# A change to a kernel

A Trainium2 kernel in raw Bass for eight cores. Each change is traced through the code before it is run; then its result is given, and at the end why.

## The inputs

The reference program's inputs, by name, type and shape, before any split over the cores:

~~~text
x: float32 [16, 512, 384]
adj: float32 [16, 512, 512]
L0_gnn_Wq: float32 [384, 384]
L0_gnn_Wk: float32 [384, 384]
L0_gnn_Wv: float32 [384, 384]
L0_gnn_bv: float32 [384]
L0_gnn_Wo: float32 [384, 384]
L0_gnn_bo: float32 [384]
L1_gnn_Wq: float32 [384, 384]
L1_gnn_bq: float32 [384]
L1_gnn_Wk: float32 [384, 384]
L1_gnn_bk: float32 [384]
L1_gnn_Wv: float32 [384, 384]
L1_gnn_bv: float32 [384]
L1_gnn_beta: float32 []
~~~

## The kernel

This version passes the check below. Parts that the changes do not touch are left out, as marked.

~~~python
from contextlib import ExitStack
from concourse import mybir
F32 = mybir.dt.float32
F32R = mybir.dt.float32r
ALU = mybir.AluOpType
ACT = mybir.ActivationFunctionType
P = 128
CORES = 8
ALL_GRAPHS = 16
B = ALL_GRAPHS // CORES
N, D, H = 512, 384, 12
HD = D // H
GH = P // HD
G = H // GH
C = N // P
HALF = N // 2
BLOCKS = 2 * G
PAIRS = GH * BLOCKS
SLOTS_OF_UNIT = 2 * PAIRS
STACK = 3 * HD
AHEAD = 2
HELD = AHEAD + 1
RING = 3
SBANKS, TBANKS = 2, 3
MASKED = -9000000000000000.0
LN_EPS = 1e-5
BIG = 3.0e38
DMA = 16
PIECES = 9
FIRST_PIECES, SECOND_PIECES = 3, 6
ONE = 2
PARTS = {"x": 1, "q": 1, "k": 2, "v": 2, "n": 1, "w": 1, "r": 1}
FIRST_STEPS = [("q", 0), ("k", 0), ("v", 0), ("v", 1), ("v", 2), ("v", 3), 0, 1, 2, 3, ("q", 1), ("k", 1)]
SCHEDULES = {
# ... lines 35 to 49 left out
        ("q", "next", 1, 39), ("v", "next", 3, 42), ("k", "next", 1, 45)],
    (1, 1): [
        ("n", "post", 0, 7), ("n", "post", 1, 8), ("n", "post", 2, 9), ("n", "post", 3, 11),
        ("q", "own", 2, 14), ("k", "own", 2, 16), ("n", "own", 0, 46), ("n", "own", 1, 46)],
}
ON_DVE = {
    (0, 0): (2, 5, 7, 14, 20, 23, 27, 29, 35, 36, 42, 43),
    (0, 1): (2, 3, 13, 16, 21, 25, 28, 31, 32, 39, 46),
    (1, 0): (1, 3, 6, 7, 10, 12, 17, 22, 27, 28, 31, 32, 38, 39, 44, 45),
    (1, 1): (4, 7, 14, 17, 22, 26, 30, 31, 33, 35, 36, 39, 40, 43, 44, 45),
}
SPLIT_ATTENDED = (12, 13, 14)
BIAS_SLOTS = (37, 39, 43, 46)
NORM_SLOT = (21, 14)
NORMED_SLOT = (23, 24)
WEIGH_AT = (1, 3, 4, 4)
O_COPY_AT = 6
UNITS = tuple(ON_DVE)
class Unit:
    def __init__(self, layer, graph):
        self.layer, self.graph = layer, graph
    def before(self):
        return Unit(self.layer, self.graph - 1) if self.graph or not self.layer else Unit(0, B - 1)
LAST = Unit(1, B - 1)
class Signal:
    def __init__(self, sem, layer0=1, layer1=None):
        self.sem = sem
        self.per = (layer0, layer0 if layer1 is None else layer1)
    def at(self, unit, count):
        return unit.graph * self.per[unit.layer] + unit.layer * B * self.per[0] + count
    def begun(self, unit, count):
        return self.at(unit, count) > 0
def is_last(unit):
    return unit.layer == LAST.layer and unit.graph == LAST.graph
def bank(jobs, n):
    return (len(jobs) - n) % 2
def place(p):
    block = p // GH
    return block, block // 2, block % 2, p % GH
def two_layer_graph_attention(nc, x, x_turned, adj, wq0, wk0, wv0, bv0, wo0, bo0,
                              wq1, bq1, wk1, bk1, wv1, bv1, beta, out):
    with ExitStack() as ctx:
        def sb(name, shape, dt=F32):
            return ctx.enter_context(nc.sbuf_tensor(name, [P] + shape, dt))
        def signal(name, layer0=1, layer1=None):
            return Signal(ctx.enter_context(nc.semaphore(name)), layer0, layer1)
        ident = sb("ident", [P])
        raw = sb("raw", [G * D])
        adj_raw = raw[:, 0:2 * N].rearrange("p (c n) -> p c n", c=2)
# ... lines 99 to 118 left out
        qk = sb("qk", [4, N], F32R)
        q_lo, q_hi, k_hi, k_lo = (qk[:, i, :] for i in range(4))
        stack = sb("stack", [H, 2, N], F32R)
        v_sb = sb("v_sb", [G, C, P])
        minus_s = sb("minus_s", [HELD, 2, N])
        probs = minus_s
        probsT = sb("probsT", [2, GH, C, HALF])
        minus_max = sb("minus_max", [RING, 2, GH])
        sums = sb("sums", [RING, 2, GH])
        live_row = sb("live_row", [C, H])
        rinv = sb("rinv", [C, H])
        oT = sb("oT", [G, N])
        stats = sb("stats", [C, 6])
# ... lines 132 to 134 left out
        ps_s = ctx.enter_context(nc.psum_tensor("ps_s", [P, SBANKS, N], F32))
        ps_t = ctx.enter_context(nc.psum_tensor("ps_t", [P, TBANKS, C, P], F32))
        ps_o = ctx.enter_context(nc.psum_tensor("ps_o", [P, N], F32))
        ps_jobs = ctx.enter_context(nc.psum_tensor("ps_jobs", [P, 2, N], F32))
# ... lines 139 to 149 left out
        xin_loaded = [signal(f"xin_loaded{i}") for i in range(B)]
        raw_loaded = signal("raw_loaded", 2 * DMA)
        stacked = [signal(f"stacked{h}", 3 * DMA) for h in range(H)]
        scored = signal("scored", 2 * PAIRS)
        maxed = signal("maxed", 2 * PAIRS)
        expd = signal("expd", 2 * PAIRS)
        turned = signal("turned", 2 * PAIRS)
        turned_out_act, turned_out_dve = signal("turned_out_act"), signal("turned_out_dve")
        o_ready, o_out = signal("o_ready", BLOCKS), signal("o_out", BLOCKS)
        inverting = signal("inverting", 3 * BLOCKS, 0)
        inverted = signal("inverted", BLOCKS)
        spread_out = signal("spread_out", G, 0)
        bias_masked = signal("bias_masked", 0, C)
# ... lines 163 to 179 left out
        def nodes(t, unit):
            return t[unit.graph].rearrange("(c p) d -> p c d", p=P)
        def features(t):
            return t.rearrange("(t p) n -> p t n", p=P)
        def wide(tile):
            return tile.rearrange("p (t n) -> p t n", t=G)
        first_raw = probsT[:].rearrange("p b h c q -> p (b h c q)")
        xT_raw = wide(first_raw[:, 0:G * N])
        v_raw = wide(first_raw[:, G * N:G * N + G * D])
        xT_next_raw = wide(scratch[:].rearrange("p c d -> p (c d)"))
        q_raw = wide(x_rows[:, 1].rearrange("p c d -> p (c d)")[:, 0:G * D])
        k_raw = wide(oT[:].rearrange("p g n -> p (g n)")[:, 0:G * D])
        one, rest, every = slice(0, P), slice(P, D), slice(0, D)
        q_scale = (float(D) ** -0.5, float(HD) ** -0.5)
        pieces = [(wq0, 0, one, q_raw, q_scale[0]), (wk0, 1, one, k_raw, 1.0), (wv0, 2, every, v_raw, 1.0),
                  (wq0, 0, rest, q_raw, q_scale[0]), (wk0, 1, rest, k_raw, 1.0), (wo0, None, every, q_raw, 1.0),
                  (wv1, 2, every, wide(raw[:]), 1.0), (wq1, 0, every, wide(raw[:]), q_scale[1]),
                  (wk1, 1, every, wide(raw[:]), 1.0)]
        def parts_of(i):
            _, m, columns, landed, factor = pieces[i]
            hi, lo = (wo_hi[:], wo_lo[:]) if m is None else (w_hi[:, m], w_lo[:, m])
            return hi[:, :, columns], lo[:, :, columns], landed[:, :, columns], factor
        def units(body):
            body(Unit(0, 0), None, Unit(0, 1))
            body(Unit(0, 1), Unit(0, 0), Unit(1, 0))
            body(Unit(1, 0), Unit(0, 1), Unit(1, 1))
            body(Unit(1, 1), Unit(1, 0), None)
        def jobs_in(slot, own, post, nxt):
            jobs = SCHEDULES[own.layer, own.graph]
            whose_unit = {"own": own, "post": post, "next": nxt}
            return [(kind, whose_unit[whose], i, slot - start, bank(jobs, n))
                    for n, (kind, whose, i, start) in enumerate(jobs) if start <= slot < start + PARTS[kind]]
        def jobs_done(slot, own, post, nxt):
            return [(kind, unit, i, b) for kind, unit, i, part, b in jobs_in(slot, own, post, nxt)
                    if part == PARTS[kind] - 1]
        def first_steps():
            jobs = [step for step in FIRST_STEPS if step not in range(2 * AHEAD)]
            return [step if step in range(2 * AHEAD) else (step[0], Unit(0, 0), step[1], bank(jobs, jobs.index(step)))
                    for step in FIRST_STEPS]
        def last_jobs():
            return [("n", LAST, i, i % 2) for i in range(C // 2, C)]
        def coming(slot, own, nxt):
            unit, t = (own, slot + 2 * AHEAD) if slot + 2 * AHEAD < SLOTS_OF_UNIT \
                else (nxt, slot + 2 * AHEAD - SLOTS_OF_UNIT)
            return None if unit is None else (unit, t // 2, t % 2)
        def copied_by_dve(unit, slot):
            return slot in ON_DVE[unit.layer, unit.graph]
        def turned_out(unit, t):
            place_in_order = UNITS.index((unit.layer, unit.graph))
            if t < 0:
                place_in_order, t = place_in_order - 1, t + SLOTS_OF_UNIT
            if place_in_order < 0:
                return None
            on_dve = [slot in ON_DVE[u] for u in UNITS[:place_in_order + 1] for slot in range(SLOTS_OF_UNIT)]
            on_dve = on_dve[:place_in_order * SLOTS_OF_UNIT + t + 1]
            return (turned_out_dve.sem, sum(on_dve)) if on_dve[-1] else (turned_out_act.sem, on_dve.count(False))
        block = ctx.enter_context(nc.Block())
        @block.sync
        def _(sp):
            def load_weight(i):
                source, _, columns, landed, _ = pieces[i]
                sp.dma_start(landed[:, :, columns], features(source)[:, :, columns]).then_inc(w_loaded[i].sem, DMA)
            def load_raw_weight(i):
                if i > SECOND_PIECES:
                    sp.wait_ge(w_pool_out.sem, i - FIRST_PIECES)
                load_weight(i)
            def load_adj(unit, half):
                if bias_out.begun(unit, 2 * half):
                    sp.wait_ge(bias_out.sem, bias_out.at(unit, 2 * half))
                sp.dma_start(adj_raw, nodes(adj, unit)[:, 2 * half:2 * half + 2, :]).then_inc(raw_loaded.sem, DMA)
            def load_xin(graph):
                sp.dma_start(x_rows[:, graph], nodes(x, Unit(0, graph))).then_inc(xin_loaded[graph].sem, DMA)
            def store(unit):
                for c in range(C):
                    sp.wait_ge(normed.sem, normed.at(unit, c + 1))
                    sp.dma_start(out[unit.graph, P * c:P * c + P], x_rows[:, unit.graph, c]).then_inc(stored.sem, DMA)
            def stack_group(unit, g):
                sp.wait_ge(job_out["q"].sem, job_out["q"].at(unit, g + 1))
                sp.wait_ge(job_out["k"].sem, job_out["k"].at(unit, g + 1))
                for h in range(GH):
                    for row, (first, step) in enumerate(((1, 1), (0, 2), (1, 2))):
                        sp.dma_start(stack[HD * row:HD * row + HD, GH * g + h].bitcast(F32),
                                     qk[HD * h:HD * h + HD, first:first + step + 1:step, :].bitcast(F32))\
                            .then_inc(stacked[GH * g + h].sem, DMA)
            def unit(own, post, nxt):
                starting = post is None
                switching = nxt is not None and nxt.layer != own.layer
                if switching:
                    sp.wait_ge(bias_out.sem, bias_out.at(own, C))
                    load_raw_weight(6)
                stack_group(own, 1)
                if starting:
                    sp.wait_ge(w_pool_out.sem, 1)
                    load_weight(5)
                    sp.wait_ge(v_placed.sem, v_placed.at(own, G))
                    sp.dma_start(xT_next_raw, features(x_turned[1])).then_inc(xT_next_loaded.sem, DMA)
                if switching:
                    load_raw_weight(7)
                elif nxt is not None:
                    load_adj(nxt, 0)
                stack_group(own, 2)
                if starting:
                    sp.wait_ge(w_pool_out.sem, 3)
                    load_xin(1)
                if switching:
                    load_raw_weight(8)
                if post is not None and post.layer:
                    store(post)
                if nxt is not None:
                    if switching:
                        sp.wait_ge(w_pool_out.sem, 6)
                        load_adj(nxt, 0)
                    stack_group(nxt, 0)
                    load_adj(nxt, 1)
            first = Unit(0, 0)
            load_weight(0)
            load_weight(1)
            for t in range(G):
                sp.dma_start(xT_raw[:, t], x_turned[0, P * t:P * t + P]).then_inc(xT_loaded[t].sem, DMA)
            for i in (2, 3, 4):
                load_weight(i)
            load_adj(first, 0)
            sp.dma_start(bv_row[:, 0, :], bv0.partition_broadcast(P)).then_inc(setup_loaded.sem, DMA)
            sp.dma_start(bv_row[:, 1, :], bv1.partition_broadcast(P)).then_inc(setup_loaded.sem, DMA)
            sp.dma_start(bo_row[:], bo0.partition_broadcast(P)).then_inc(setup_loaded.sem, DMA)
            sp.dma_start(beta_col[:], beta.partition_broadcast(P)).then_inc(setup_loaded.sem, DMA)
            sp.dma_start(bq_col[:], bq1.rearrange("(g p) -> p g", p=P),
                         allow_slow_non_contiguous=True).then_inc(setup_loaded.sem, DMA)
            sp.dma_start(bk_col[:], bk1.rearrange("(g p) -> p g", p=P),
                         allow_slow_non_contiguous=True).then_inc(setup_loaded.sem, DMA)
            stack_group(first, 0)
            load_adj(first, 1)
            load_xin(0)
            units(unit)
            store(LAST)
            sp.wait_ge(stored.sem, B * C * DMA)
        @block.gpsimd
        def _(pool):
            def factors(which, columns):
                return factor_col[:, which, None, None].to_broadcast([P, G, columns])
            def split_weight(i):
                hi, lo, landed, factor = parts_of(i)
                n = i - FIRST_PIECES
                pool.wait_ge(w_loaded[i].sem, DMA)
                if i >= SECOND_PIECES:
                    read_by = job_ready["vqk"[i - SECOND_PIECES]]
                    pool.wait_ge(read_by.sem, read_by.at(Unit(1, 0), 0))
                columns = hi.shape[2]
                if factor != 1.0:
# ... lines 329 to 334 left out
            def split_next_x(own):
                pool.wait_ge(xT_next_loaded.sem, DMA)
                pool.wait_ge(job_ready["k"].sem, job_ready["k"].at(own, G))
                for t in range(G):
# ... lines 339 to 344 left out
            def make_bias(unit, c):
# ... lines 346 to 349 left out
                if c % 2 == 0:
                    pool.wait_ge(raw_loaded.sem, raw_loaded.at(unit, DMA * (c // 2 + 1)))
                if unit.layer == 0:
                    pool.tensor_tensor(to, raw_rows, raw_rows, ALU.add).then_inc(bias_out.sem, 1)
                else:
                    pool.tensor_scalar(to, raw_rows, 0.0, MASKED, ALU.is_le, ALU.mult).then_inc(bias_masked.sem, 1)
            def att_lo_part(unit, g):
                pool.wait_ge(att_hi_out.sem, att_hi_out.at(unit, g + 1))
                pool.tensor_tensor(attT_lo[:, g, :], oT[:, g, :], attT_hi[:, g, :].bitcast(F32),
                                   ALU.subtract).then_inc(att_lo_out.sem, 1)
            def add_output_bias(unit):
                rows = x_rows[:, unit.graph]
                pool.wait_ge(xin_loaded[unit.graph].sem, DMA)
                pool.tensor_tensor(rows, rows, bo_row[:, None, :].to_broadcast([P, C, D]), ALU.add)\
                    .then_inc(bo_added.sem, 1)
# ... lines 365 to 370 left out
            def invert_deviation(unit, done, chunks):
                pool.wait_ge(var_out.sem, var_out.at(unit, done))
                pool.tensor_tensor(rstd[:, chunks], var_eps[:, chunks], pow_col[:, chunks], ALU.pow)\
                    .then_inc(rstd_out.sem, 1)
# ... lines 375 to 380 left out
            def place_values(unit, g):
                pool.wait_ge(job_out["v"].sem, job_out["v"].at(unit, C))
                before = unit.before()
                if o_ready.begun(before, 2 * g + 2):
                    pool.wait_ge(o_ready.sem, o_ready.at(before, 2 * g + 2))
                cols = slice(P * g, P * g + P)
                pool.tensor_tensor(v_sb[:, g], v_new[:, :, cols],
                                   bv_row[:, unit.layer, None, cols].to_broadcast([P, C, P]),
                                   ALU.add).then_inc(v_placed.sem, 1)
            def unit(own, post, nxt):
                switching = nxt is not None and nxt.layer != own.layer
                if post is None:
                    for c in range(2, C):
                        make_bias(own, c)
                    for g in range(2):
                        place_values(own, g)
                place_values(own, 2)
                if post is None:
                    split_weight(5)
                    add_output_bias(own)
                    split_next_x(own)
                elif post.layer == 0:
                    pool.wait_ge(v_placed.sem, v_placed.at(own, G))
                    for g in range(G):
                        spread_inverse(post, g)
                    if switching:
                        split_weight(6)
                    for g in range(G):
                        att_lo_part(post, g)
                    if switching:
                        split_weight(7)
                else:
                    add_residual(post, range(C))
                if post is not None:
                    invert_deviation(post, 1, slice(0, C))
                if switching:
                    pool.wait_ge(normed.sem, normed.at(post, C))
                    split_weight(8)
                    add_output_bias(own)
                if nxt is not None:
                    for c in range(C):
                        make_bias(nxt, c)
                    place_values(nxt, 0)
                    place_values(nxt, 1)
            pool.memset(ident[:], 0.0).then_inc(setup_pool.sem, 1)
            pool.memset(pow_col[:], -0.5).then_inc(setup_pool.sem, 1)
            for n, factor in enumerate((*q_scale, 1.0)):
# ... lines 428 to 434 left out
            split_weight(4)
            pool.wait_ge(setup_loaded.sem, 6 * DMA)
            pool.tensor_scalar(bq_col[:], bq_col[:], q_scale[1], None, ALU.mult).then_inc(setup_scaled.sem, 1)
            units(unit)
# ... lines 439 to 442 left out
        def _(pe):
# ... lines 444 to 450 left out
            def cols(tile, *at):
                lead, (a, b) = at[:-1], at[-1]
                return lambda t: tile[(slice(None), *lead, t, slice(a, b))]
# ... lines 454 to 465 left out
            def job(kind, unit, i, part, ps_job):
                of = PARTS[kind]
                w, xT = (w_hi, w_lo), (xT_hi, xT_lo)
                if kind == "x":
                    if i == 0:
                        pe.wait_ge(normed.sem, normed.at(Unit(0, unit.graph), C))
                    for c in range(C):
                        mm = pe.transpose(ps_job[:, P * c:P * c + P], x_rows[:, unit.graph, c, P * i:P * i + P],
                                          ident[:])
                elif kind in "qk":
                    m = "qk".index(kind)
                    if kind == "q" and i == unit.layer == unit.graph == 0:
                        mm = first_query_product(ps_job)
                    else:
                        pe.wait_ge(job_out["x"].sem, job_out["x"].at(unit, G))
                        if unit.layer or i:
                            pe.wait_ge(w_pool_out.sem, 5 + m if unit.layer else 1 + m)
                        else:
                            pe.wait_ge(first_lo_out.sem, 1 + m)
                        mm = products(ps_job, [cols(t, m, (P * i, P * i + P)) for t in w],
                                      [cols(t, (0, N)) for t in xT], part, of)
                elif kind == "v":
                    if i == 0 and part == 0:
                        pe.wait_ge(job_out["x"].sem, job_out["x"].at(unit, G))
                        weights_split, count = (w_pool_out, 4) if unit.layer else (first_lo_out, 3)
                        pe.wait_ge(weights_split.sem, count)
                    mm = products(ps_job[:, 0:D], [cols(t, (P * i, P * i + P)) for t in xT],
                                  [cols(t, 2, (0, D)) for t in w], part, of)
                elif kind == "n":
                    if i % 2 == 0:
                        pe.wait_ge(o_out.sem, o_out.at(unit, BLOCKS - 1 + i // 2))
                    for g in range(G):
                        mm = pe.transpose(ps_job[:, P * g:P * g + P], oT[:, g, P * i:P * i + P], ident[:])
                elif kind == "r":
                    pe.wait_ge(spread_out.sem, spread_out.at(unit, i + 1))
                    for c in range(C):
                        mm = pe.transpose(ps_job[:, P * c:P * c + P], spread[:, i, P * c:P * c + P], ident[:])
                elif kind == "w":
                    if i == 0:
                        pe.wait_ge(w_pool_out.sem, 3)
                        pe.wait_ge(att_lo_out.sem, att_lo_out.at(unit, G))
                    mm = products(ps_job[:, 0:D], [cols(t, (P * i, P * i + P)) for t in (attT_hi, attT_lo)],
                                  [cols(t, (0, D)) for t in (wo_hi, wo_lo)], part, of)
                if part == of - 1:
                    mm.then_inc(job_ready[kind].sem, 1)
            holder = {}
            def side_job(kind, unit, i, part, bank):
                if part == 0:
                    if bank in holder:
                        before, its_unit, n = holder[bank]
                        pe.wait_ge(job_out[before].sem, job_out[before].at(its_unit, n + 1))
                    holder[bank] = kind, unit, i
                job(kind, unit, i, part, ps_jobs[:, bank])
            def score(unit, p, c):
                _, g, half, h = place(p)
                head, t = GH * g + h, 2 * p + c
                if half == 0 and c == 0:
                    pe.wait_ge(stacked[head].sem, stacked[head].at(unit, 3 * DMA))
                if maxed.begun(unit, t - SBANKS + 1):
                    pe.wait_ge(maxed.sem, maxed.at(unit, t - SBANKS + 1))
                q0 = P * (2 * half + c)
                pe.matmul(ps_s[:, t % SBANKS, :], stack[0:STACK, head, 0, q0:q0 + P],
                          stack[0:STACK, head, 1, :], start=True, stop=True).then_inc(scored.sem, 1)
            def turn(unit, p, c):
                t = 2 * p + c
                out_of_bank = turned_out(unit, t - TBANKS)
                if out_of_bank is not None:
                    pe.wait_ge(*out_of_bank)
                pe.wait_ge(expd.sem, expd.at(unit, t + 1))
                for kc in range(C):
                    mm = pe.transpose(ps_t[:, t % TBANKS, kc, :], probs[:, p % HELD, c, P * kc:P * kc + P], ident[:])
                mm.then_inc(turned.sem, 1)
            def weigh_values(unit, b, kc):
                g, half = b // 2, b % 2
                if half == 0 and kc == 0:
                    pe.wait_ge(v_placed.sem, v_placed.at(unit, g + 1))
                if kc == 0:
                    end = 2 * GH * (b + 1)
                    for t in {copied_by_dve(unit, t): t for t in range(end - 2 * GH, end)}.values():
                        pe.wait_ge(*turned_out(unit, t))
                    if o_out.begun(unit, b):
                        pe.wait_ge(o_out.sem, o_out.at(unit, b))
                for h in range(GH):
                    mm = pe.matmul(ps_o[HD * h:HD * h + HD, HALF * half:HALF * half + HALF],
                                   v_sb[:, g, kc, HD * h:HD * h + HD], probsT[:, b % 2, h, kc, :],
                                   start=(kc == 0), stop=(kc == C - 1))
                if kc == C - 1:
                    mm.then_inc(o_ready.sem, 1)
            def unit(own, post, nxt):
                for slot in range(SLOTS_OF_UNIT):
                    scoring = coming(slot, own, nxt)
                    if scoring is not None:
                        score(*scoring)
                    turn(own, slot // 2, slot % 2)
                    for kc in [kc for kc, at in enumerate(WEIGH_AT) if at == slot % (2 * GH)]:
                        if slot > 2 * GH:
                            weigh_values(own, slot // (2 * GH) - 1, kc)
                        elif post is not None:
                            weigh_values(post, BLOCKS - 1, kc)
                    for todo in jobs_in(slot, own, post, nxt):
                        side_job(*todo)
            pe.wait_ge(setup_pool.sem, 6)
            for step in first_steps():
                if isinstance(step, int):
                    score(Unit(0, 0), step // 2, step % 2)
                else:
                    kind, its_unit, i, its_bank = step
                    for part in range(PARTS[kind]):
# ... lines 574 to 580 left out
        def _(act):
            def split_weight(i):
                hi, _, landed, factor = parts_of(i)
                act.wait_ge(w_loaded[i].sem, DMA)
                act.activation(hi, landed, ACT.Copy, scale=factor).then_inc(first_hi_out.sem, 1)
            def job(kind, unit, i, bank):
                if kind not in "xqkv":
                    return
                ps_job = ps_jobs[:, bank]
                act.wait_ge(job_ready[kind].sem, job_ready[kind].at(unit, i + 1))
                if kind == "v":
                    if i == 0 and v_placed.begun(unit, 0):
                        act.wait_ge(v_placed.sem, v_placed.at(unit, 0))
                        post = unit.before().before()
                        if post.layer:
                            act.wait_ge(summed.sem, summed.at(post, C))
                        elif post.graph >= 0:
                            act.wait_ge(job_ready["r"].sem, job_ready["r"].at(post, G))
                    act.activation(v_new[:, i, :], ps_job[:, 0:D], ACT.Copy).then_inc(job_out["v"].sem, 1)
                    return
                if kind in "qk":
                    before, g = (unit, i - 1) if i else (unit.before(), G - 1)
                    for head in range(GH * g, GH * g + GH):
                        if stacked[head].begun(before, 3 * DMA):
                            act.wait_ge(stacked[head].sem, stacked[head].at(before, 3 * DMA))
                to = {"x": xT_hi[:, i, :], "q": q_hi, "k": k_hi}[kind]
                if kind in "qk" and unit.layer:
                    col = (bq_col if kind == "q" else bk_col)[:, i:i + 1]
                    done = act.activation(to, ps_job, ACT.Identity, bias=col)
                else:
                    done = act.activation(to, ps_job, ACT.Copy)
                done.then_inc(job_hi[kind].sem, 1)
            def att_hi_part(unit, own, g):
                act.wait_ge(job_ready["k"].sem, job_ready["k"].at(own, G))
                act.wait_ge(job_out["r"].sem, job_out["r"].at(unit, g + 1))
                act.activation(attT_hi[:, g, :], oT[:, g, :], ACT.Copy).then_inc(att_hi_out.sem, 1)
            def exponentials(unit, p, c):
                b, _, _, h = place(p)
                if p % GH == 0 and c == 0:
                    if inverted.begun(unit, b - RING + 1):
                        act.wait_ge(inverted.sem, inverted.at(unit, b - RING + 1))
                act.wait_ge(maxed.sem, maxed.at(unit, 2 * p + c + 1))
                act.activation(probs[:, p % HELD, c, :], minus_s[:, p % HELD, c, :], ACT.Exp,
                               bias=minus_max[:, b % RING, c, h:h + 1], scale=-1.0,
                               accum_out=sums[:, b % RING, c, h:h + 1]).then_inc(expd.sem, 1)
            def turned_copy(unit, t):
                b, _, _, h = place(t // 2)
                c = t % 2
                if o_ready.begun(unit, b - 1):
                    act.wait_ge(o_ready.sem, o_ready.at(unit, b - 1))
                act.wait_ge(turned.sem, turned.at(unit, t + 1))
                act.activation(probsT[:, b % 2, h, :, P * c:P * c + P], ps_t[:, t % TBANKS],
                               ACT.Copy).then_inc(turned_out_act.sem, 1)
            def o_copy(unit, b):
                g, half = b // 2, b % 2
                before = unit.before()
                act.wait_ge(o_ready.sem, o_ready.at(unit, b + 1))
                if before.layer and g == 0:
                    act.wait_ge(job_ready["n"].sem, job_ready["n"].at(before, 2 * half + 2))
                elif not before.layer and half == 0 and att_lo_out.begun(before, g + 1):
                    act.wait_ge(att_lo_out.sem, att_lo_out.at(before, g + 1))
                cols = slice(HALF * half, HALF * half + HALF)
                act.activation(oT[:, g, cols], ps_o[:, cols], ACT.Copy).then_inc(o_out.sem, 1)
            def unit(own, post, nxt):
                for slot in range(SLOTS_OF_UNIT):
                    if slot:
                        for todo in jobs_done(slot - 1, own, post, nxt):
                            job(*todo)
                    if post is not None and post.layer == 0 and slot in SPLIT_ATTENDED:
                        att_hi_part(post, own, SPLIT_ATTENDED.index(slot))
                    if slot % (2 * GH) == O_COPY_AT:
                        if slot > 2 * GH:
                            o_copy(own, slot // (2 * GH) - 1)
                        elif post is not None:
                            o_copy(post, BLOCKS - 1)
                    if not copied_by_dve(own, slot):
                        turned_copy(own, slot)
                    scoring = coming(slot, own, nxt)
                    if scoring is not None:
                        exponentials(*scoring)
            split_weight(0)
            split_weight(1)
            for t in range(G):
                act.wait_ge(xT_loaded[t].sem, DMA)
                act.activation(xT_hi[:, t, :], xT_raw[:, t, :], ACT.Copy).then_inc(xT_first_hi.sem, 1)
            split_weight(2)
            for step in first_steps():
                if isinstance(step, int):
                    exponentials(Unit(0, 0), step // 2, step % 2)
                else:
                    job(*step)
            act.wait_ge(first_lo_out.sem, 3)
            act.wait_ge(w_pool_out.sem, 2)
            act.wait_ge(setup_scaled.sem, 1)
            units(unit)
            o_copy(LAST, BLOCKS - 1)
        @block.vector
        def _(dve):
            def carry_wait():
                dve.sem_inc(waits_carried.sem, 1)
# ... lines 681 to 685 left out
            def finish_bias(unit, c):
                dve.wait_ge(bias_masked.sem, bias_masked.at(unit, c + 1))
                dve.scalar_tensor_tensor(bias[:, c, :], adj_raw[:, c % 2, :], beta_col[:, 0:1], bias[:, c, :], ALU.mult,
                                         ALU.add).then_inc(bias_out.sem, 1)
            def maxima(unit, p, c):
                b, g, half, h = place(p)
                if h == 0 and g == 0:
                    dve.wait_ge(bias_out.sem, bias_out.at(unit, 2 * half + c + 1))
                dve.wait_ge(scored.sem, scored.at(unit, 2 * p + c + 1))
                carry_wait()
                dve.tensor_tensor_reduce(minus_s[:, p % HELD, c, :], ps_s[:, (2 * p + c) % SBANKS, :],
                                         bias[:, 2 * half + c, :], -1.0, BIG, ALU.add, ALU.min,
                                         minus_max[:, b % RING, c, h:h + 1]).then_inc(maxed.sem, 1)
            def invert(unit, b):
                g, half = b // 2, b % 2
                at = (slice(None), slice(2 * half, 2 * half + 2), slice(GH * g, GH * g + GH))
                dve.wait_ge(expd.sem, expd.at(unit, 2 * GH * (b + 1)))
                before = unit.before()
                if b == 0 and not before.layer and before.graph >= 0:
                    dve.wait_ge(spread_out.sem, spread_out.at(before, G))
                s, m = sums[:, b % RING], minus_max[:, b % RING]
                if unit.layer:
                    dve.reciprocal(rinv[at], s).then_inc(inverted.sem, 1)
                    return
                dve.reciprocal(rinv[at], s).then_inc(inverting.sem, 1)
                dve.tensor_scalar(live_row[at], s, float(N), None, ALU.is_equal).then_inc(inverting.sem, 1)
                dve.wait_ge(inverting.sem, inverting.at(unit, 3 * b + 2))
                dve.scalar_tensor_tensor(live_row[at], m, 0.0, live_row[at], ALU.is_equal,
                                         ALU.mult).then_inc(inverting.sem, 1)
                dve.wait_ge(inverting.sem, inverting.at(unit, 3 * b + 3))
                dve.tensor_scalar(live_row[at], live_row[at], -1.0, 1.0, ALU.mult, ALU.add)\
                    .then_inc(inverted.sem, 1)
            def turned_copy(unit, t):
                b, _, _, h = place(t // 2)
                c = t % 2
                if o_ready.begun(unit, b - 1):
                    dve.wait_ge(o_ready.sem, o_ready.at(unit, b - 1))
                dve.wait_ge(turned.sem, turned.at(unit, t + 1))
                dve.tensor_copy(probsT[:, b % 2, h, :, P * c:P * c + P],
                                ps_t[:, t % TBANKS]).then_inc(turned_out_dve.sem, 1)
            def row_stats(unit, c):
                dve.wait_ge(summed.sem, summed.at(unit, c + 1))
                dve.bn_stats(stats[:, c, :], x_rows[:, unit.graph, c, :]).then_inc(stats_out.sem, 1)
            def job(kind, unit, i, bank):
                if kind == "v":
                    return
                ps_job = ps_jobs[:, bank]
                if kind in job_hi:
                    dve.wait_ge(job_hi[kind].sem, job_hi[kind].at(unit, i + 1))
                    hi, lo = {"x": (xT_hi[:, i, :], xT_lo[:, i, :]), "q": (q_hi, q_lo), "k": (k_hi, k_lo)}[kind]
                    if kind in "qk" and unit.layer:
                        col = (bq_col if kind == "q" else bk_col)[:, i:i + 1]
                        done = dve.scalar_tensor_tensor(lo, ps_job, col, hi.bitcast(F32), ALU.add, ALU.subtract)
                    else:
                        done = dve.tensor_tensor(lo, ps_job, hi.bitcast(F32), ALU.subtract)
                    done.then_inc(job_out[kind].sem, 1)
                    return
                dve.wait_ge(job_ready[kind].sem, job_ready[kind].at(unit, i + 1))
                if kind == "n":
                    if i % 2 == 0:
                        dve.wait_ge(inverted.sem, inverted.at(unit, BLOCKS - 1 + i // 2))
                    if i == 0:
                        dve.wait_ge(v_placed.sem, v_placed.at(unit, G if is_last(unit) else 2 * G))
                    dve.tensor_tensor(out_rows[:, i, :].rearrange("p (h d) -> p h d", h=H),
                                      ps_job[:, 0:D].rearrange("p (h d) -> p h d", h=H),
                                      rinv[:, i, :, None].to_broadcast([P, H, HD]),
                                      ALU.mult).then_inc(job_out["n"].sem, 1)
                    if i and not is_last(unit):
                        row_stats(unit, i - 1)
                elif kind == "r":
                    if i == G - 1:
                        dve.wait_ge(o_out.sem, o_out.at(unit, BLOCKS))
                    dve.tensor_tensor(oT[:, i, :], ps_job, oT[:, i, :], ALU.mult).then_inc(job_out["r"].sem, 1)
                elif kind == "w":
                    if i == 0:
                        dve.wait_ge(bo_added.sem, bo_added.at(unit, 1))
                    rows = x_rows[:, unit.graph, i, :]
                    dve.tensor_tensor(rows, ps_job[:, 0:D], rows, ALU.add).then_inc(summed.sem, 1)
                    row_stats(unit, i)
            def layer_norm_mean(unit, first, end):
                dve.wait_ge(stats_out.sem, stats_out.at(unit, end))
                carry_wait()
                for c in range(first, end):
                    dve.bn_aggr(mean_var[:, c, :], stats[:, c, :]).then_inc(mean_out.sem, 1)
                dve.wait_ge(mean_out.sem, mean_out.at(unit, end))
                dve.tensor_scalar(var_eps[:, first:end], mean_var[:, first:end, 1], LN_EPS, None, ALU.add)\
                    .then_inc(var_out.sem, 1)
# ... lines 773 to 777 left out
            def add_last_residual(c):
                dve.wait_ge(job_out["n"].sem, job_out["n"].at(LAST, c + 1))
                dve.tensor_tensor(x_rows[:, LAST.graph, c, :], out_rows[:, c, :], x_rows[:, LAST.graph, c, :],
                                  ALU.add).then_inc(summed.sem, 1)
            def unit(own, post, nxt):
                for slot in range(SLOTS_OF_UNIT):
                    if slot % (2 * GH) == C:
                        if slot > 2 * GH:
                            invert(own, slot // (2 * GH) - 1)
                        elif post is not None:
                            invert(post, BLOCKS - 1)
                    scoring = coming(slot, own, nxt)
                    if scoring is not None:
                        maxima(*scoring)
                    if copied_by_dve(own, slot):
                        turned_copy(own, slot)
                    if slot:
                        for todo in jobs_done(slot - 1, own, post, nxt):
                            job(*todo)
                    if nxt is not None and nxt.layer and slot in BIAS_SLOTS:
                        finish_bias(nxt, BIAS_SLOTS.index(slot))
                    if post is not None:
                        if slot == NORM_SLOT[post.layer]:
                            if post.layer:
                                row_stats(post, C - 1)
                            layer_norm_mean(post, 0, C)
                        if 0 <= slot - NORMED_SLOT[post.layer] < C:
                            layer_norm(post, slot - NORMED_SLOT[post.layer])
# ... lines 806 to 811 left out
            split_weight(2)
            for step in first_steps():
                if isinstance(step, int):
                    maxima(Unit(0, 0), step // 2, step % 2)
                else:
                    job(*step)
            units(unit)
            invert(LAST, BLOCKS - 1)
            half = C // 2
            for c in range(half):
                row_stats(LAST, c)
            layer_norm_mean(LAST, 0, half)
            for c, todo in enumerate(last_jobs(), start=half):
                job(*todo)
                add_last_residual(c)
# ... lines 827 to 831 left out
_INS = ["x", "x_turned", "adj", "L0_gnn_Wq", "L0_gnn_Wk", "L0_gnn_Wv", "L0_gnn_bv", "L0_gnn_Wo", "L0_gnn_bo",
        "L1_gnn_Wq", "L1_gnn_bq", "L1_gnn_Wk", "L1_gnn_bk", "L1_gnn_Wv", "L1_gnn_bv", "L1_gnn_beta"]
_TRANSPOSED = ("L0_gnn_Wq", "L0_gnn_Wk", "L0_gnn_Wv", "L0_gnn_Wo")
_SPLIT = ("x", "x_turned", "adj")
def kernel(**inputs):
# ... lines 837 to 842 left out
    for name in _INS:
# ... lines 844 to 850 left out
        args.append(nc.dram_tensor(f"in_{name}_dram", shape, _mybir.dt.from_np(a.dtype), kind="ExternalInput").ap())
    o = nc.dram_tensor("out_0_dram", (B, N, D), F32, kind="ExternalOutput").ap()
# ... lines 853 to 856 left out
~~~

## The check

Each version is built for the chip and then run in the instruction-level simulator with its race detector on. The run must end, and the outputs must be finite and agree with the reference within bounds. A version can fail by a data race, a semaphore race, a deadlock, NaN or inf, wrong values, a read of memory that it has not written, or a refusal by the build. The simulator fills memory that was never written with NaN and refuses most reads of bytes that still belong to an earlier tile.

## Change 1, to the kernel above

~~~diff
--- before.py
+++ after.py
@@ -53,17 +53,18 @@
         ("q", "own", 2, 14), ("k", "own", 2, 16), ("n", "own", 0, 46), ("n", "own", 1, 46)],
 }
 ON_DVE = {
-    (0, 0): (2, 5, 7, 14, 20, 23, 27, 29, 35, 36, 42, 43),
-    (0, 1): (2, 3, 13, 16, 21, 25, 28, 31, 32, 39, 46),
-    (1, 0): (1, 3, 6, 7, 10, 12, 17, 22, 27, 28, 31, 32, 38, 39, 44, 45),
-    (1, 1): (4, 7, 14, 17, 22, 26, 30, 31, 33, 35, 36, 39, 40, 43, 44, 45),
+    (0, 0): (10, 14, 20, 26, 36, 42),
+    (0, 1): (2, 10, 14, 20, 26, 42),
+    (1, 0): (2, 10, 14, 20, 26, 42),
+    (1, 1): (4, 10, 14, 20, 26, 30, 33, 35, 37, 39, 42, 44, 46),
 }
 SPLIT_ATTENDED = (12, 13, 14)
 BIAS_SLOTS = (37, 39, 43, 46)
 NORM_SLOT = (21, 14)
 NORMED_SLOT = (23, 24)
-WEIGH_AT = (1, 3, 4, 4)
-O_COPY_AT = 6
+WEIGH_AT = (4, 7)
+O_COPY_AT = (6, 9)
+SWAP_AHEAD = 2
 UNITS = tuple(ON_DVE)
 class Unit:
     def __init__(self, layer, graph):
@@ -86,6 +87,13 @@
 def place(p):
     block = p // GH
     return block, block // 2, block % 2, p % GH
+def has_swaps(unit, b):
+    return b % 2 == 0 and not (is_last(unit) and b == BLOCKS - 2)
+def swapped_on_dve(unit, t):
+    return t % 2 == 1 and has_swaps(unit, t // (2 * GH))
+def turns():
+    units = [Unit(*u) for u in UNITS]
+    return [(unit.layer, unit.graph, t) for unit in units for t in range(SLOTS_OF_UNIT) if not swapped_on_dve(unit, t)]
 def two_layer_graph_attention(nc, x, x_turned, adj, wq0, wk0, wv0, bv0, wo0, bo0,
                               wq1, bq1, wk1, bk1, wv1, bv1, beta, out):
     with ExitStack() as ctx:
@@ -122,7 +130,8 @@
         v_sb = sb("v_sb", [G, C, P])
         minus_s = sb("minus_s", [HELD, 2, N])
         probs = minus_s
-        probsT = sb("probsT", [2, GH, C, HALF])
+        probsT = sb("probsT", [2, 2, C, GH, C, HD])
+        swapped = sb("swapped", [C, GH, C, HD])
         minus_max = sb("minus_max", [RING, 2, GH])
         sums = sb("sums", [RING, 2, GH])
         live_row = sb("live_row", [C, H])
@@ -153,7 +162,9 @@
         scored = signal("scored", 2 * PAIRS)
         maxed = signal("maxed", 2 * PAIRS)
         expd = signal("expd", 2 * PAIRS)
-        turned = signal("turned", 2 * PAIRS)
+        turned = signal("turned")
+        swap_out = signal("swap_out", G * GH)
+        moved = signal("moved", G * C * C * DMA)
         turned_out_act, turned_out_dve = signal("turned_out_act"), signal("turned_out_dve")
         o_ready, o_out = signal("o_ready", BLOCKS), signal("o_out", BLOCKS)
         inverting = signal("inverting", 3 * BLOCKS, 0)
@@ -183,7 +194,7 @@
             return t.rearrange("(t p) n -> p t n", p=P)
         def wide(tile):
             return tile.rearrange("p (t n) -> p t n", t=G)
-        first_raw = probsT[:].rearrange("p b h c q -> p (b h c q)")
+        first_raw = probsT[:].rearrange("p b e a h c q -> p (b e a h c q)")
         xT_raw = wide(first_raw[:, 0:G * N])
         v_raw = wide(first_raw[:, G * N:G * N + G * D])
         xT_next_raw = wide(scratch[:].rearrange("p c d -> p (c d)"))
@@ -222,17 +233,28 @@
             unit, t = (own, slot + 2 * AHEAD) if slot + 2 * AHEAD < SLOTS_OF_UNIT \
                 else (nxt, slot + 2 * AHEAD - SLOTS_OF_UNIT)
             return None if unit is None else (unit, t // 2, t % 2)
-        def copied_by_dve(unit, slot):
-            return slot in ON_DVE[unit.layer, unit.graph]
-        def turned_out(unit, t):
-            place_in_order = UNITS.index((unit.layer, unit.graph))
-            if t < 0:
-                place_in_order, t = place_in_order - 1, t + SLOTS_OF_UNIT
-            if place_in_order < 0:
+        def ahead(slot, own, nxt, n):
+            if slot + n < SLOTS_OF_UNIT:
+                return own, slot + n
+            return None if nxt is None else (nxt, slot + n - SLOTS_OF_UNIT)
+        def due(slot, at, own, post):
+            for b in range(BLOCKS):
+                if 2 * GH * (b + 1) + at[has_swaps(own, b)] == slot:
+                    yield own, b
+                if post is not None and 2 * GH * (b + 1) + at[has_swaps(post, b)] == SLOTS_OF_UNIT + slot:
+                    yield post, b
+        all_turns = turns()
+        turn_of = {turn: n for n, turn in enumerate(all_turns)}
+        by_dve = [t in ON_DVE[layer, graph] for layer, graph, t in all_turns]
+        def copied_by_dve(unit, t):
+            return t in ON_DVE[unit.layer, unit.graph]
+        def nth_turn_out(n):
+            if n < 0:
                 return None
-            on_dve = [slot in ON_DVE[u] for u in UNITS[:place_in_order + 1] for slot in range(SLOTS_OF_UNIT)]
-            on_dve = on_dve[:place_in_order * SLOTS_OF_UNIT + t + 1]
-            return (turned_out_dve.sem, sum(on_dve)) if on_dve[-1] else (turned_out_act.sem, on_dve.count(False))
+            count = by_dve[:n + 1].count(by_dve[n])
+            return (turned_out_dve.sem if by_dve[n] else turned_out_act.sem), count
+        def nth(unit, t):
+            return turn_of[unit.layer, unit.graph, t]
         block = ctx.enter_context(nc.Block())
         @block.sync
         def _(sp):
@@ -261,6 +283,18 @@
                         sp.dma_start(stack[HD * row:HD * row + HD, GH * g + h].bitcast(F32),
                                      qk[HD * h:HD * h + HD, first:first + step + 1:step, :].bitcast(F32))\
                             .then_inc(stacked[GH * g + h].sem, DMA)
+            def move_block(unit, b):
+                if not has_swaps(unit, b):
+                    return
+                sp.wait_ge(swap_out.sem, swap_out.at(unit, GH * (b // 2 + 1)))
+                if o_ready.begun(unit, b - 1):
+                    sp.wait_ge(o_ready.sem, o_ready.at(unit, b - 1))
+                to = probsT[:, b % 2, 1].rearrange("p a h c q -> p a (h c q)")
+                for a in range(C):
+                    for kq in range(C):
+                        sp.dma_start(to[HD * kq:HD * kq + HD, a],
+                                     swapped[HD * a:HD * a + HD, kq].rearrange("p h c q -> p (h c q)"))\
+                            .then_inc(moved.sem, DMA)
             def unit(own, post, nxt):
                 starting = post is None
                 switching = nxt is not None and nxt.layer != own.layer
@@ -273,6 +307,7 @@
                     load_weight(5)
                     sp.wait_ge(v_placed.sem, v_placed.at(own, G))
                     sp.dma_start(xT_next_raw, features(x_turned[1])).then_inc(xT_next_loaded.sem, DMA)
+                move_block(own, 0)
                 if switching:
                     load_raw_weight(7)
                 elif nxt is not None:
@@ -281,6 +316,7 @@
                 if starting:
                     sp.wait_ge(w_pool_out.sem, 3)
                     load_xin(1)
+                move_block(own, 2)
                 if switching:
                     load_raw_weight(8)
                 if post is not None and post.layer:
@@ -291,6 +327,7 @@
                         load_adj(nxt, 0)
                     stack_group(nxt, 0)
                     load_adj(nxt, 1)
+                move_block(own, 4)
             first = Unit(0, 0)
             load_weight(0)
             load_weight(1)
@@ -528,12 +565,13 @@
                           stack[0:STACK, head, 1, :], start=True, stop=True).then_inc(scored.sem, 1)
             def turn(unit, p, c):
                 t = 2 * p + c
-                out_of_bank = turned_out(unit, t - TBANKS)
+                n = nth(unit, t)
+                out_of_bank = nth_turn_out(n - TBANKS)
                 if out_of_bank is not None:
                     pe.wait_ge(*out_of_bank)
                 pe.wait_ge(expd.sem, expd.at(unit, t + 1))
                 for kc in range(C):
-                    mm = pe.transpose(ps_t[:, t % TBANKS, kc, :], probs[:, p % HELD, c, P * kc:P * kc + P], ident[:])
+                    mm = pe.transpose(ps_t[:, n % TBANKS, kc, :], probs[:, p % HELD, c, P * kc:P * kc + P], ident[:])
                 mm.then_inc(turned.sem, 1)
             def weigh_values(unit, b, kc):
                 g, half = b // 2, b % 2
@@ -541,13 +579,17 @@
                     pe.wait_ge(v_placed.sem, v_placed.at(unit, g + 1))
                 if kc == 0:
                     end = 2 * GH * (b + 1)
-                    for t in {copied_by_dve(unit, t): t for t in range(end - 2 * GH, end)}.values():
-                        pe.wait_ge(*turned_out(unit, t))
+                    own_turns = [t for t in range(end - 2 * GH, end) if not swapped_on_dve(unit, t)]
+                    for t in {copied_by_dve(unit, t): t for t in own_turns}.values():
+                        pe.wait_ge(*nth_turn_out(nth(unit, t)))
+                    if has_swaps(unit, b):
+                        pe.wait_ge(moved.sem, moved.at(unit, C * C * DMA * (b // 2 + 1)))
                     if o_out.begun(unit, b):
                         pe.wait_ge(o_out.sem, o_out.at(unit, b))
                 for h in range(GH):
                     mm = pe.matmul(ps_o[HD * h:HD * h + HD, HALF * half:HALF * half + HALF],
-                                   v_sb[:, g, kc, HD * h:HD * h + HD], probsT[:, b % 2, h, kc, :],
+                                   v_sb[:, g, kc, HD * h:HD * h + HD],
+                                   probsT[:, b % 2, :, :, h, kc].rearrange("p e a q -> p (e a) q"),
                                    start=(kc == 0), stop=(kc == C - 1))
                 if kc == C - 1:
                     mm.then_inc(o_ready.sem, 1)
@@ -556,12 +598,11 @@
                     scoring = coming(slot, own, nxt)
                     if scoring is not None:
                         score(*scoring)
-                    turn(own, slot // 2, slot % 2)
-                    for kc in [kc for kc, at in enumerate(WEIGH_AT) if at == slot % (2 * GH)]:
-                        if slot > 2 * GH:
-                            weigh_values(own, slot // (2 * GH) - 1, kc)
-                        elif post is not None:
-                            weigh_values(post, BLOCKS - 1, kc)
+                    if not swapped_on_dve(own, slot):
+                        turn(own, slot // 2, slot % 2)
+                    for whose, b in due(slot, WEIGH_AT, own, post):
+                        for kc in range(C):
+                            weigh_values(whose, b, kc)
                     for todo in jobs_in(slot, own, post, nxt):
                         side_job(*todo)
             pe.wait_ge(setup_pool.sem, 6)
@@ -628,8 +669,9 @@
                 c = t % 2
                 if o_ready.begun(unit, b - 1):
                     act.wait_ge(o_ready.sem, o_ready.at(unit, b - 1))
-                act.wait_ge(turned.sem, turned.at(unit, t + 1))
-                act.activation(probsT[:, b % 2, h, :, P * c:P * c + P], ps_t[:, t % TBANKS],
+                n = nth(unit, t)
+                act.wait_ge(turned.sem, n + 1)
+                act.activation(probsT[:, b % 2, c, :, h], ps_t[:, n % TBANKS].rearrange("p c (a q) -> p a c q", a=C),
                                ACT.Copy).then_inc(turned_out_act.sem, 1)
             def o_copy(unit, b):
                 g, half = b // 2, b % 2
@@ -648,12 +690,9 @@
                             job(*todo)
                     if post is not None and post.layer == 0 and slot in SPLIT_ATTENDED:
                         att_hi_part(post, own, SPLIT_ATTENDED.index(slot))
-                    if slot % (2 * GH) == O_COPY_AT:
-                        if slot > 2 * GH:
-                            o_copy(own, slot // (2 * GH) - 1)
-                        elif post is not None:
-                            o_copy(post, BLOCKS - 1)
-                    if not copied_by_dve(own, slot):
+                    for whose, b in due(slot, O_COPY_AT, own, post):
+                        o_copy(whose, b)
+                    if not swapped_on_dve(own, slot) and not copied_by_dve(own, slot):
                         turned_copy(own, slot)
                     scoring = coming(slot, own, nxt)
                     if scoring is not None:
@@ -720,9 +759,18 @@
                 c = t % 2
                 if o_ready.begun(unit, b - 1):
                     dve.wait_ge(o_ready.sem, o_ready.at(unit, b - 1))
-                dve.wait_ge(turned.sem, turned.at(unit, t + 1))
-                dve.tensor_copy(probsT[:, b % 2, h, :, P * c:P * c + P],
-                                ps_t[:, t % TBANKS]).then_inc(turned_out_dve.sem, 1)
+                n = nth(unit, t)
+                dve.wait_ge(turned.sem, n + 1)
+                dve.tensor_copy(probsT[:, b % 2, c, :, h], ps_t[:, n % TBANKS].rearrange("p c (a q) -> p a c q", a=C))\
+                    .then_inc(turned_out_dve.sem, 1)
+            def swap(unit, t):
+                p, (b, _, _, h) = t // 2, place(t // 2)
+                if h == 0 and moved.begun(unit, C * C * DMA * (b // 2)):
+                    dve.wait_ge(moved.sem, moved.at(unit, C * C * DMA * (b // 2)))
+                dve.wait_ge(expd.sem, expd.at(unit, t + 1))
+                dve.transpose(swapped[:, :, h].rearrange("p k c q -> p c k q"),
+                              probs[:, p % HELD, t % 2, :].rearrange("p (c k q) -> p c k q", c=C, k=C))\
+                    .then_inc(swap_out.sem, 1)
             def row_stats(unit, c):
                 dve.wait_ge(summed.sem, summed.at(unit, c + 1))
                 dve.bn_stats(stats[:, c, :], x_rows[:, unit.graph, c, :]).then_inc(stats_out.sem, 1)
@@ -789,6 +837,9 @@
                     scoring = coming(slot, own, nxt)
                     if scoring is not None:
                         maxima(*scoring)
+                    swapping = ahead(slot, own, nxt, SWAP_AHEAD)
+                    if swapping is not None and swapped_on_dve(*swapping):
+                        swap(*swapping)
                     if copied_by_dve(own, slot):
                         turned_copy(own, slot)
                     if slot:
@@ -815,6 +866,9 @@
                     maxima(Unit(0, 0), step // 2, step % 2)
                 else:
                     job(*step)
+            for t in range(SWAP_AHEAD):
+                if swapped_on_dve(Unit(0, 0), t):
+                    swap(Unit(0, 0), t)
             units(unit)
             invert(LAST, BLOCKS - 1)
             half = C // 2
~~~

### Trace

1. The diff, in order.
- `ON_DVE`: new slot sets. `WEIGH_AT`, `O_COPY_AT` become pairs indexed by `has_swaps`; `SWAP_AHEAD` is 2.
- `has_swaps`, `swapped_on_dve`, `turns`: odd t in blocks 0, 2, 4, except block 4 of `LAST`.
- `probsT` becomes [2, 2, C, GH, C, HD]; `swapped` is new, 8192 bytes per partition.
- `turned` becomes a global count; `swap_out` has 12 per unit; `moved` has 768 per unit.
- `ahead`, `due`, `nth`, `nth_turn_out` replace `turned_out`.
- SP: `move_block` for blocks 0, 2, 4, with 16 DMAs each.
- PE: turns are skipped for swapped slots, `ps_t` bank is n % 3, and the `weigh_values` operand and times change.
- ACT, DVE: new copy layout and times; DVE gains `swap`.

2. Layout size. The old `probsT` is 2·4·4·256 = 8192 floats and the new one is 2·2·4·4·4·32 = 8192. `first_raw` still flattens it in storage order, so its views keep their bytes.

3. Does `swapped` fit? Several declarations are left out, so an exact total cannot be formed. The printed allocations come to about 128.7 kB with the new 8 kB. Uses imply about 80 kB more, if `v_new`, `spread` and `out_rows` share `scratch`, and `attT` shares `xT`, as their waits suggest. That is near 209.3 kB against about 212,800 bytes. This remains a risk, not a finding. PSUM is unchanged at 2+3+1+2 = 8 banks.

4. Is the transpose placed correctly? Input partition 32a+i, column 128c+32k+j, becomes partition 32a+j at `swapped[k, h, c, i]` under 32×32 block transposes. The move sends partitions 32a.. of `swapped[:, kq]` to partitions 32kq.. at `probsT[b%2, 1, a, h, c, q]`. The result is key 128c+32kq+j and query 128+32a+i. The turned copy puts `ps_t[c, 32a+q]` into `[c_query, a, h, c, q]`, which is the same convention.
PE reads `probsT[:, b % 2, :, :, h, kc]`: e has stride 2048 and a has stride 512, so (e a) merges to 8 steps of 512, with 32 elements inside. That is 256 queries in order for 256 output columns. Values agree.

5. Legality. The transpose is SBUF to SBUF with both dims multiples of 32, as the Trainium skill's VectorE page allows. Its operands have three free dims of 4, 4, 32. Each DMA is [32, 512] on both sides, with partitions taken from dim 0 only. Copies out of PSUM land in SBUF as fp32. Nothing is refused by the printed rules.

6. Turn counts. In unit (0,0) the turns are t = 0, 2, 4, 6, 8, 9, 10, ...; n = 0, 1, 2, 3, 4, 5, 6. Turn n=3 (t=6) uses bank 0 and waits for n=0, an ACT copy with count 1. t=10 is n=6, the first DVE copy, so `by_dve[:7].count(True)` is 1. The readers wait for `turned` ≥ n+1 and use bank n % 3. Does any `ON_DVE` entry name a swapped slot? The first three units list only even slots. `LAST` lists 33, 35, 37, 39, which lie in block 4 without swaps. Every turn has exactly one copier.

7. Schedule of weighs. Block 0 is weighed at slot 15 and copied out at 17; block 1 at 20 and 22; block 2 at 31 and 33; block 3 at 36 and 38; block 4 at 47 and next slot 1; block 5 at next 4 and 6. In `LAST`, block 4 goes at 44 and 46. Order is kept. Can PE write the one `ps_o` bank while ACT reads the other half? `pe.wait_ge(o_out.sem, o_out.at(unit, b))` makes each block wait for all earlier copies. The final block relies on the unchanged, unprinted tail.

8. Early readers of `oT`. For (1,1), post `n` at 7 waits for `o_out` 5, which is block 4's copy at slot 1. `n` at 9 waits for 6, copied at 6. `n` own 0 at 46 in `LAST` waits for 5, from ACT slot 46 after PE slot 44; nothing there needs PE slot 46's job. The WAR wait on `att_lo_out` stays in `o_copy`. Closed.

9. Does the ring of three pairs still protect the rows swapped? `maxima` at odd slot s writes t=s+4 over t=s-2. The swap of s-2 was issued at DVE slot s-4, before the maxima of t=s+2 at slot s-2. The score of t=s+4 waits for that maxima's `maxed`, and the maxima of t=s+4 waits for that score's `scored`, so it follows the swap. Even rows are read by PE before the score whose `scored` the maxima awaits. The swap itself waits for `expd.at(unit, t + 1)`, so it reads exponentials.

10. `swap_out` and `moved`. Block 0: t=1 in the prologue, t=3, 5, 7 at DVE slots 1, 3, 5, giving 4. SP waits for 4, then 16 DMAs give 256. Block 2's first swap, at slot 15, waits for `moved` ≥ 256 before overwriting `swapped`. Block 4 ends at slot 37 with 12. The next unit's t=1 swap at slot 47 waits for 768. In `LAST` the bases are 36 and 2304; only two blocks follow. No later DMA can fill an earlier count, because its swaps sit behind the full earlier `moved`. This satisfies the DMA page's full-count rule.

11. Overwriting `probsT[0, 1]`. `move_block` waits for `o_ready.at(unit, b - 1)`: for b=2 that is block 0 weighed; for b=0 it is the previous unit's block 4. PE waits for `moved.at(unit, 256 * (b // 2 + 1))` before reading. In `LAST` block 4, engine copies to this half wait for `o_ready` through block 2, which followed its `moved`. Closed both ways.

12. Could the first move overwrite `v_raw`, floats 1536 to 2687? The move starts at 2048 after t=7's swap, which needs `expd` 8. ACT issues that inside `units`, behind `act.wait_ge(first_lo_out.sem, 3)` and its own hi split. The left-out part of DVE `split_weight` is not guessed at; the printed wait puts the move after three lo splits.

13. Deadlock through SP's single order? Unit (0,0): `stack_group(own,1)` uses q1 and k1 from the prologue; `w_pool_out` 1 and `v_placed` come from Pool, and then move 0 needs DVE slot 5. Move 2 needs DVE slot 21 and block 0's weigh at 15, before PE slot 31; `stack_group(own, 2)` ahead of it needs jobs due before the score at slot 28. In (1,1) those jobs are at 14 and 16.
Move 4 sits behind `stack_group(nxt, 0)`, whose jobs must precede slot 44, and `load_adj(nxt, 1)`, which needs `bias_out` 2. For layer 1 that is DVE slot 39; for layer 0 it is Pool, with the left-out lines of `make_bias` not guessed at. Both precede slot 47, where PE and DVE wait for the move. In the switching unit, `w_pool_out` 6 follows layer norm at slots 23 to 26. No edge runs back.

14. ACT and DVE copies of block b wait for block b-2. For even b that weigh is at PE slot 8b-1, one slot ahead of the first copy at 8b; PE issues it without needing that copy. The 3-bank wait concerns older turns only. `place_values(own, 2)` waits for all six of the previous unit, weighed at own slot 4, and is needed later. Closed.

15. Weighing. No fault was met. The riskiest new access is the DMA write into `probsT`, closed before by `o_ready.at(unit, b - 1)` and after by PE's `moved` wait. Remaining doubt lies in the unseen SBUF total and builder checks on the many-dim transpose and the 3-D moving operand. The forecast is a pass.

Verdict before the run: it passes the check (chance of passing: 82 in 100).

### Result

The version passed the check.

## Why change 1 passed

A near version deadlocked:

~~~text
DeadlockException: Deadlock detected!
simulate(): machine quiescent with 23 timeline(s) still parked — deadlock:
  core 0 I-3058: parked on SemWait { wait: SyncWait { sync_type: semaphore, id: 147, ant_name: Some("o_out"), wait_mode: sem_ge_imm, wait_value: Some(23), wait_reg: None }, receive_overhead_ns: 29 }
  core 0 I-4136: parked on SemWait { wait: SyncWait { sync_type: semaphore, id: 141, ant_name: Some("turned"), wait_mode: sem_ge_imm, wait_value: Some(148), wait_reg: None }, receive_overhead_ns: 8 }
[cut]
~~~

From that version to this one:

~~~diff
--- before.py
+++ after.py
@@ -63,6 +63,6 @@
 NORM_SLOT = (21, 14)
 NORMED_SLOT = (23, 24)
-WEIGH_AT = (15, 4)
-O_COPY_AT = (17, 6)
+WEIGH_AT = (4, 7)
+O_COPY_AT = (6, 9)
 SWAP_AHEAD = 2
 UNITS = tuple(ON_DVE)
@@ -240,8 +240,7 @@
         def due(slot, at, own, post):
             for b in range(BLOCKS):
-                begins = 2 * GH * (b + 1) + at[b % 2] - (2 * GH if b % 2 == 0 else 0)
-                if begins == slot:
+                if 2 * GH * (b + 1) + at[has_swaps(own, b)] == slot:
                     yield own, b
-                if post is not None and begins - SLOTS_OF_UNIT == slot:
+                if post is not None and 2 * GH * (b + 1) + at[has_swaps(post, b)] == SLOTS_OF_UNIT + slot:
                     yield post, b
         all_turns = turns()
~~~

The easiest place to break was the last unit. After its slot 47 no later unit exists to finish a late block, and PE takes `("n", "own", 0, 46)`, which waits for `o_out.at(unit, BLOCKS - 1 + i // 2)`, that is 18 + 5 = 23.

The passing `due` uses `at[has_swaps(own, b)]`. Block 4 of `LAST` has no swaps, so it is weighed at 40 + 4 = 44 and copied out by ACT at 40 + 6 = 46, ahead of that wait.

The near version chose by `b % 2`. Its block 4 was weighed at 40 + 15 - 8 = 47 and due for copy at 40 + 17 - 8 = 49, a slot that `LAST` does not have. All other blocks get the same slots in both versions. `o_out` therefore stopped at 18 + 4 = 22.

I-3058, parked on `o_out` 23, is likely PE's `n` wait at slot 46. I-4136, parked on `turned` 148, is likely ACT's copy of t=47. There are 3 × 36 + 40 = 148 turns, so 148 is the last one, which PE would issue only at slot 47. That places PE's stop at slot 46, not in the later weighing of block 5, which also waits for 23. The deciding rule comes from the code: a block must be weighed ahead of PE's in-order wait for its count, and its copy must be issued and need nothing behind that wait.

The trace in hindsight. The forecast was right. Step 8 decided it: the `n` wait in `LAST` is fed "from ACT slot 46 after PE slot 44", with step 7's 44 and 46 for block 4. Step 3 rested on left-out declarations and a guess of about 80 kB. Steps 12 and 13 leaned on unprinted parts of `split_weight`, `make_bias` and the layer norm, and step 7 on the unprinted tail. The pass settles for this build and simulator the space doubt of step 3 and the operand doubts of step 15. No chip run is shown.

To carry over. When a software-pipelined stage is given later slots for some blocks, list the slots of the last unit by hand: each stage must fall inside its range or be issued by the tail, and come before the first in-order wait that needs its count.
